# A change to a kernel

A Trainium2 kernel in raw Bass. Each change is traced through the code before it is run; then its result is given, and at the end why.

## The inputs

The reference program's inputs, by name, type and shape:

~~~text
L0_attn_a_x: float32 [1, 2048, 128]
L0_attn_a_Wq: float32 [128, 128]
L0_attn_a_bq: float32 [128]
L0_attn_a_Wk: float32 [128, 128]
L0_attn_a_bk: float32 [128]
L0_attn_a_Wv: float32 [128, 128]
L0_attn_a_bv: float32 [128]
L0_attn_a_Wo: float32 [128, 128]
L0_attn_a_bo: float32 [128]
L0_attn_a_projection: float32 [16, 32, 8]
L0_attn_b_Wq: float32 [128, 128]
L0_attn_b_bq: float32 [128]
L0_attn_b_Wk: float32 [128, 128]
L0_attn_b_bk: float32 [128]
L0_attn_b_Wv: float32 [128, 128]
L0_attn_b_bv: float32 [128]
L0_attn_b_Wo: float32 [128, 128]
L0_attn_b_bo: float32 [128]
L0_attn_b_g: float32 [16]
L0_attn_b_Wg1: float32 [64, 128]
L0_attn_b_bg1: float32 [64]
L0_attn_b_Wg2: float32 [16, 64]
L0_attn_b_bg2: float32 [16]
L0_ffn_prototypes: float32 [32, 128]
L0_ffn_B: float32 [32, 16, 128]
L0_ffn_A: float32 [32, 128, 16]
L0_ffn_bias: float32 [32, 128]
L0_ffn_temp: float32 []
L1_attn_a_w_attn: float32 [128, 384]
L1_attn_a_w_proj: float32 [128, 128]
L1_attn_b_Wq: float32 [128, 128]
L1_attn_b_bq: float32 [128]
L1_attn_b_Wk: float32 [128, 128]
L1_attn_b_bk: float32 [128]
L1_attn_b_Wv: float32 [128, 128]
L1_attn_b_bv: float32 [128]
L1_attn_b_Wr: float32 [128, 512]
L1_attn_b_br: float32 [512]
L1_attn_b_Wo: float32 [128, 128]
L1_attn_b_bo: float32 [128]
L1_ffn_Wg: float32 [128, 8]
L1_ffn_W1: float32 [8, 128, 256]
L1_ffn_W2: float32 [8, 256, 128]
~~~

## The kernel

This version passes the check below. Parts that the changes do not touch are left out, as marked.

~~~python
from contextlib import ExitStack
import concourse.bass as bass
from concourse import mybir
ALU = mybir.AluOpType
ACT = mybir.ActivationFunctionType
AX = mybir.AxisListType.X
F32 = mybir.dt.float32
F16 = mybir.dt.float16
I32 = mybir.dt.int32
U32 = mybir.dt.uint32
P = 128
T = 2048
D = 128
NT = T // P
TPC = 4
NC = NT // TPC
CT = TPC * P
H = 16
DH = D // H
NF = 32
HID = D // 2
NP = 32
RANK = 16
RD = 32
E = 8
FF = 256
FB = FF // P
BITS = 30
CAP = T // E
HG = 4
VW = DH + 1
LN_EPS = 1e-5
RROW = 3 * (RD + DH)
S_COS = 64.0
S_PHI = 64.0
S_ROT = 8.0
class Steps:
    def __init__(self, eng, sem):
        self.eng, self.sem = eng, sem
        self.base, self.n, self.reg, self.per = 0, 0, None, 0
    def done(self, ins):
        self.mark(ins)
        self.wait()
    def mark(self, ins):
        ins.then_inc(self.sem, 1)
        self.n += 1
    def wait(self):
        v = self.base + self.n
        self.eng.wait_ge(self.sem, v if self.reg is None else self.reg * self.per + v)
    def enter(self, reg, per):
        self.reg, self.per, self.base, self.n = reg, per, self.base + self.n, 0
    def leave(self, times):
        assert self.n == self.per, (self.n, self.per)
        self.base, self.n, self.reg = self.base + self.per * times, 0, None
def hybrid_kernel(nc, A, out, n_sub=8):
    ctx = ExitStack()
    with ctx:
        def sb(name, shape, dt=F32):
            return ctx.enter_context(nc.sbuf_tensor(name, shape, dt))
        def sem(name):
            return ctx.enter_context(nc.semaphore(name))
        banks = ctx.enter_context(nc.psum_tensor("banks", [P, 8, 512], F32))
        ps = [banks[:, i, :] for i in range(8)]
        X = sb("X", [P, NT, D])
# ... lines 65 to 71 left out
        ident = sb("ident", [P, P])
# ... lines 73 to 76 left out
        BIG = sb("BIG", [P, 2 * H * T], F16)
        W4K = sb("W4K", [P, 8, 512])
        big32 = BIG[:, :].bitcast(F32)
        def big_words(kib, *shape):
            size = 1
            for x in shape:
                size *= x
            flat = big32[:, int(kib * 256):int(kib * 256) + size]
            names = "abcd"[:len(shape)]
            return flat.rearrange("p (" + " ".join(names) + ") -> p " + " ".join(names), **dict(zip(names[1:], shape[1:])))
# ... lines 87 to 112 left out
        probs = sb("probs", [P, 2, HG, 512])
# ... lines 114 to 116 left out
        KQ = BIG[:, 0:4 * 2 * T].rearrange("p (g a t) -> p g a t", g=HG, a=2)
# ... lines 118 to 120 left out
        RQ = BIG[:, 0:H * T].rearrange("p (h t) -> p h t", h=H)
        RK = BIG[:, H * T:2 * H * T].rearrange("p (h t) -> p h t", h=H)
        vgrp = W4K[:, 0:4, :].rearrange("p a (t h w) -> p (a t) h w", h=HG, w=32)
        osb = W4K[:, 4, :]
        oden = sb("oden", [P, HG * 4])
        OT = sb("OT", [P, 17, 4, HG * DH])
# ... lines 127 to 258 left out
        scores_ready = sem("scores_ready")
        exp_done = sem("exp_done")
        pv_done = sem("pv_done")
        os_clear = sem("os_clear")
        os_ready = sem("os_ready")
        oT_psum = sem("oT_psum")
        oT_taken = sem("oT_taken")
# ... lines 266 to 305 left out
        def col(ap, n):
            return ap.unsqueeze(len(ap.shape)).broadcast_to([*ap.shape, n])
        def rep(ap, n):
            return ap.unsqueeze(1).broadcast_to([ap.shape[0], n, *ap.shape[1:]])
# ... lines 310 to 331 left out
            def load_experts(s):
                sp.wait_ge(var_ready, s + 1)
                sp.dma_start(m_w1, A["m_w1"].rearrange("e d f -> d e f")).then_inc(wm_in, 16)
                sp.dma_start(m_w2.rearrange("p e b o -> p (e b) o"),
                             A["m_w2"].rearrange("e (b p) o -> p (e b) o", p=P)).then_inc(wm_in, 16)
            def spread_queries(n):
                sp.wait_ge(qz_clear, 1)
                with sp.Fori(0, NC) as c:
                    sp.wait_ge(kq_ready, c * 4 + (16 * n + 4))
                    for j in range(HG):
                        rows = slice(32 * j, 32 * j + 32)
                        sp.dma_start(Qz[rows, j:H:HG, bass.ds(c * CT, CT)],
                                     KQ[rows, :, 0, bass.ds(c * CT, CT)]).then_inc(qz_ready, 16)
# ... lines 345 to 371 left out
        WA_IN = 16 * (4 + H)
        WF_IN = 16 * 5
        WB_IN = 16 * 8
        WC_IN = 16 * 2
        WM_IN = 16
        WR_IN = 16 * 6
        assert (S_ROT * S_ROT).is_integer()
        @block.gpsimd
        def _(pool):
            pool.memset(a_proj[:, :], 0.0).then_inc(consts, 1)
            pool.memset(ident[:, :], 0.0).then_inc(pool_step, 1)
            pool.memset(ident16[:, :], 0.0).then_inc(pool_step, 1)
            pool.wait_ge(pool_step, 2)
            for m in (ident, ident16):
                pool.affine_select(out=m[:, :], in_=m[:, :], compare_op=ALU.not_equal, fill=1.0, base=0,
                                   pattern=[[-1, P]], channel_multiplier=1).then_inc(consts, 1)
            pool.memset(ones[:, :], 1.0).then_inc(consts, 1)
            pool.memset(vaug[:, :, :, :], 1.0).then_inc(consts, 1)
            pool.memset(kvblk[:, :, :], 0.0).then_inc(consts, 1)
            pool.iota(iota_n[:, :], [[1, NP]], base=0, channel_multiplier=0,
                      allow_small_or_imprecise_dtypes=True).then_inc(consts, 1)
            pool.iota(desc[:, :], [[-1, E]], base=E, channel_multiplier=0,
                      allow_small_or_imprecise_dtypes=True).then_inc(consts, 1)
            for m in (causal, below, blockm):
                pool.memset(m[:, :] if m is not blockm else m[:, :, :], 1.0).then_inc(pool_step, 1)
            pool.wait_ge(pool_step, 5)
            pool.affine_select(out=causal[:, :], in_=causal[:, :], compare_op=ALU.is_ge, fill=0.0, base=0,
                               pattern=[[1, P]], channel_multiplier=-1).then_inc(consts, 1)
            pool.affine_select(out=below[:, :], in_=below[:, :], compare_op=ALU.is_gt, fill=0.0, base=0,
                               pattern=[[1, P]], channel_multiplier=-1).then_inc(consts, 1)
            pool.affine_select(out=blockm[:, :, :], in_=blockm[:, :, :], compare_op=ALU.is_ge, fill=0.0, base=0,
                               pattern=[[-DH, H], [0, VW]], channel_multiplier=1).then_inc(pool_step, 1)
            pool.wait_ge(pool_step, 6)
            pool.affine_select(out=blockm[:, :, :], in_=blockm[:, :, :], compare_op=ALU.is_ge, fill=0.0, base=DH - 1,
                               pattern=[[DH, H], [0, VW]], channel_multiplier=-1).then_inc(consts, 1)
            pool.memset(Qz.bitcast(F32), 0.0).then_inc(qz_clear, 1)
            def group_values(n):
                pool.memset(osb, 1.0).then_inc(os_clear, 1)
                pool.memset(vgrp, 0.0).then_inc(os_clear, 1)
                pool.wait_ge(os_clear, 2 * n + 2)
                with pool.Fori(0, HG) as g:
                    pool.wait_ge(pv_done, g * (NC * NT) + (HG * NC * NT * n + 1))
                    pool.tensor_copy(vgrp[:, :, :, 0:VW], vaug[:, :, bass.ds(g * HG, HG), :]).then_inc(vgrp_ready, 1)
            if n_sub > 2:
                pool.wait_ge(v_ready, NC)
                group_values(0)
            if n_sub > 4:
                with pool.Fori(0, NT) as t:
                    pool.wait_ge(tqT_psum, t + 1)
                    pool.wait_ge(cadd_psum, t + 1)
                    pool.wait_ge(v_ready, 2 * NC)
                    pool.tensor_copy(tq[:, :], phq[:, bass.ds(t, 1), :].rearrange("p a d -> p (a d)")).then_inc(staged, 1)
                    pool.tensor_copy(tk[:, :], phk[:, bass.ds(t, 1), :].rearrange("p a d -> p (a d)")).then_inc(staged, 1)
            pool.sem_inc(xall_ready, 1)
            def keep_tokens(s, n):
                with pool.Fori(0, NC) as c:
                    pool.wait_ge(xT_ready, c + (NC * s + 1))
                    pool.tensor_copy(xall[:, bass.ds(c * CT, CT)], xnT[:, :]).then_inc(xall_ready, 1)
            if n_sub > 5:
                keep_tokens(5, 0)
            if n_sub > 6:
                pool.wait_ge(v_ready, 3 * NC)
                pool.wait_ge(m16_ready, 2)
                group_values(1)
            if n_sub > 7:
                keep_tokens(7, 1)
        CONSTS = 11
        @block.tensor
        def _(pe):
            def front(s, c):
                pe.wait_ge(xn_ready, c + (NC * s + 1))
                for t in range(TPC):
                    mm = pe.transpose(ps[0][:, t * P:(t + 1) * P], xn[:, t, :], ident[:, :])
                mm.then_inc(xT_psum, 1)
                pe.wait_ge(xT_ready, c + (NC * s + 1))
            def project_out(n, w, src, c):
                pe.wait_ge(attT_ready, c + (n + 1))
                for t in range(TPC):
                    mm = pe.matmul(ps[1][:, t * P:(t + 1) * P], src[:, t * P:(t + 1) * P], w, start=True, stop=True)
                mm.then_inc(out_psum, 1)
            def att_transposed(n, c):
                pe.wait_ge(att_ready, c + (n + 1))
                for t in range(TPC):
                    mm = pe.transpose(ps[0][:, t * P:(t + 1) * P], att[:, t, :], ident[:, :])
                mm.then_inc(attT_psum, 1)
            pe.wait_ge(consts, CONSTS)
            pe.wait_ge(wa_in, WA_IN)
            def project_qkv(w):
                for t in range(TPC):
                    for j in range(3):
                        mm = pe.matmul(ps[2 + j][:, t * P:(t + 1) * P], xnT[:, t * P:(t + 1) * P],
                                       w[:, j * D:(j + 1) * D], start=True, stop=True)
                mm.then_inc(qkv_psum, 1)
            def transpose_cos(n, c):
                pe.wait_ge(stack_ready, c + (NC * n + 1))
                for g in range(HG):
                    if g >= 2:
                        pe.wait_ge(kq_ready, c * HG + (NC * HG * n + g - 1))
                    for a, stack in enumerate((cos_q, cos_k)):
                        for t in range(TPC):
                            mm = pe.transpose(ps[5 + g % 2].bitcast(F16)[:, a * CT + t * P:a * CT + (t + 1) * P],
                                              stack[:, t * H + g * HG:t * H + (g + 1) * HG, :].rearrange("p h w -> p (h w)"),
                                              ident16[:, :])
                    mm.then_inc(stackT_psum, 1)
                pe.wait_ge(kq_ready, c * HG + (NC * HG * n + HG))
            def attend(n, keys, queries):
                def scores(g, qc, i, kt):
                    for half in range(2):
                        pe.wait_ge(exp_done, i * (2 * NT) + (2 * NT * HG * NC * n + 2 * kt + half + 1))
                        for j in (2 * half, 2 * half + 1):
                            mm = pe.matmul(ps[j], keys(g, j, kt), queries(g, j, qc), start=True, stop=True)
                        mm.then_inc(scores_ready, 1)
                def chunk(g, qc, more):
                    i = g * NC + qc
                    for kt in range(NT):
                        if kt < NT - 1:
                            scores(g, qc, i, kt + 1)
                        elif more:
                            scores(g, qc + 1, i + 1, 0)
                        pe.wait_ge(exp_done, i * (2 * NT) + (2 * NT * HG * NC * n + 2 * kt + 2 + 2))
                        if kt == 0:
                            pe.wait_ge(os_ready, i + (HG * NC * n + 1))
                            pe.wait_ge(vgrp_ready, g + (HG * n + 1))
                        for j in range(HG):
                            mm = pe.matmul(ps[4][32 * j:32 * j + 32, :], vgrp[:, kt, j, :], probs[:, kt % 2, j, :],
                                           start=(kt == 0), stop=(kt == NT - 1))
                        mm.then_inc(pv_done, 1)
                        if kt in (2, 3, 4, 5):
                            b = kt - 2
                            if b == 0:
                                pe.wait_ge(oT_taken, i + ((HG * NC + 1) * n + 1))
                            mm = pe.transpose(ps[5][:, b * P:(b + 1) * P], osb[:, b * P:(b + 1) * P], ident[:, :])
                            if b == 3:
                                mm.then_inc(oT_psum, 1)
                with pe.Fori(0, HG) as g:
                    scores(g, 0, g * NC, 0)
                    with pe.Fori(0, NC - 1) as qc:
                        chunk(g, qc, True)
                    chunk(g, NC - 1, False)
                pe.wait_ge(os_ready, HG * NC * (n + 1) + 1)
                pe.wait_ge(oT_taken, (HG * NC + 1) * n + HG * NC + 1)
                for b in range(4):
                    mm = pe.transpose(ps[5][:, b * P:(b + 1) * P], osb[:, b * P:(b + 1) * P], ident[:, :])
                mm.then_inc(oT_psum, 1)
            pe.sem_inc(pv_done, 1)
            with pe.Fori(0, NC) as c:
                front(0, c)
                project_qkv(a_wqkv)
                pe.wait_ge(qkn_ready, c + 1)
                for j in range(2):
                    for t in range(TPC):
                        mm = pe.transpose(ps[5 + j][:, t * P:(t + 1) * P], qk[:, j, t * P:(t + 1) * P], ident[:, :])
                mm.then_inc(qkT_psum, 1)
                pe.wait_ge(qkT_ready, c + 1)
                for r in range(8):
                    if r >= 3:
                        pe.wait_ge(feat_done, c * 8 + (r - 2))
                    if r < 4:
                        mm = pe.matmul(ps[2 + r % 3][:, :], qkT[:, 1, r * P:(r + 1) * P], a_proj[:, :], start=True, stop=True)
                    else:
                        f = r - 4
                        mm = pe.matmul(ps[2 + r % 3][:, :], a_proj[:, f * P:(f + 1) * P], qkT[:, 0, :], start=True, stop=True)
                    mm.then_inc(feat_psum, 1)
                pe.wait_ge(feat_done, c * 8 + 8)
                for f in range(4):
                    for t in range(TPC):
                        mm = pe.matmul(ps[7][:, f * HG * VW:(f + 1) * HG * VW], feat_k[:, t, f * P:(f + 1) * P],
                                       att_v[:, t, f * HG:(f + 1) * HG, :], start=(t == 0), stop=(t == TPC - 1))
                mm.then_inc(kv_psum, 1)
            pe.wait_ge(kvblk_ready, 1)
            for c in range(NC):
                for t in range(TPC):
                    for f in range(4):
                        mm = pe.matmul(ps[2][:, f * HG * VW:(f + 1) * HG * VW] if t == 0 else
                                       ps[2 + t][:, f * HG * VW:(f + 1) * HG * VW],
                                       feat_q[:, f, (c * TPC + t) * P:(c * TPC + t + 1) * P], kvblk[:, f, :],
                                       start=True, stop=True)
                mm.then_inc(att_psum, 1)
                att_transposed(0, c)
                project_out(0, a_wo[:, :], attT, c)
            def proto_layer(s, k):
                with pe.Fori(0, NC) as c:
                    front(s, c)
                    for t in range(TPC):
                        mm = pe.matmul(ps[1][:, t * NP:(t + 1) * NP], xnT[:, t * P:(t + 1) * P], f_proto[:, :],
                                       start=True, stop=True)
                    mm.then_inc(xp_psum, 1)
                    for t in range(TPC):
                        mm = pe.matmul(ps[2 + t][:, :], xnT[:, t * P:(t + 1) * P], f_B[:, :], start=True, stop=True)
                    mm.then_inc(h_psum, 1)
                    for t in range(TPC):
                        pe.wait_ge(hw_ready, c * TPC + (NT * k + t + 1))
                        if t >= 2:
                            pe.wait_ge(hwT_ready, c * TPC + (NT * k + t - 1))
                        for f in range(4):
                            mm = pe.transpose(ps[6 + t % 2][:, f * P:(f + 1) * P], hw[:, t, f * P:(f + 1) * P], ident[:, :])
                        mm.then_inc(hwT_psum, 1)
                    for t in range(TPC):
                        mm = pe.transpose(ps[0][0:NP, t * P:(t + 1) * P], wgt[:, t, :], ident[:, :])
                    mm.then_inc(hwT_psum, 1)
                    pe.wait_ge(hwT_ready, c * TPC + (NT * k + TPC))
                    pe.wait_ge(wgtT_ready, c + (NC * k + 1))
                    for t in range(TPC):
                        for f in range(4):
                            pe.matmul(ps[1][:, t * P:(t + 1) * P], hwT[:, t, f * P:(f + 1) * P], f_A[:, f, :],
                                      start=(f == 0), stop=False)
                        mm = pe.matmul(ps[1][:, t * P:(t + 1) * P], wgtT[:, t * P:(t + 1) * P], f_bias[:, :],
                                       start=False, stop=True)
                    mm.then_inc(y_psum, 1)
            pe.wait_ge(wf_in, WF_IN)
            pe.wait_ge(sq_ready, 1)
            pe.matmul(ps[7][:, 0:NP], ones[:, :], u2[:, 0, :], start=True, stop=True).then_inc(p2_psum, 1)
            proto_layer(1, 0)
            if n_sub > 2:
                pe.wait_ge(wb_in, WB_IN)
                with pe.Fori(0, NC) as c:
                    front(2, c)
                    pe.matmul(ps[7][0:HID, :], b_wg1[:, :], xnT[:, :], start=True, stop=True).then_inc(gate_psum, 1)
                    project_qkv(b_wqkv)
                    transpose_cos(0, c)
                pe.wait_ge(gmean_ready, 1)
                pe.matmul(ps[7][:, 0:1], b_wg2[:, :], gmean[:, :], start=True, stop=True).then_inc(glogit_psum, 1)
                pe.wait_ge(qz_ready, 16 * HG * NC)
                pe.wait_ge(os_clear, 2)
                attend(0, lambda g, j, kt: KQ[:, bass.ds(g, 1), 1, kt * P:(kt + 1) * P].rearrange("p a t -> p (a t)"),
                       lambda g, j, qc: Qz[:, bass.ds(g * HG + j, 1), bass.ds(qc * CT, CT)].rearrange("p a t -> p (a t)"))
                pe.wait_ge(wo_ready, 1)
                with pe.Fori(0, NC) as c:
                    att_transposed(NC, c)
                    project_out(NC, b_wo[:, :], attT, c)
            if n_sub > 3:
                proto_layer(3, 1)
            pe.sem_inc(tqT_psum, 1)
            pe.sem_inc(cadd_psum, 1)
            if n_sub > 4:
                pe.wait_ge(wc_in, WC_IN)
# ... lines 608 to 612 left out
                with pe.Fori(0, NT) as t:
# ... lines 614 to 616 left out
                    for h in range(H):
                        g, j = h // HG, h % HG
                        mm = pe.matmul(ps[g][:, j * P:(j + 1) * P], KQ[:, g, 1, here], Qz[:, h, here], start=True, stop=True)
                    mm.then_inc(cs_psum, 1)
                    pe.wait_ge(staged, 2 * t + 2)
                    pe.wait_ge(cstate_ready, t + 1)
                    pe.transpose(ps[5][:, 0:P], tq, ident[:, :]).then_inc(tqT_psum, 1)
                    pe.matmul(ps[6][:, 0:H * VW], tk, v_here.rearrange("p h v -> p (h v)"), start=True,
                              stop=True).then_inc(cadd_psum, 1)
                    pe.wait_ge(tqT_ready, t + 1)
                    pe.matmul(ps[7][:, 0:H * VW], tqT, cstate.rearrange("p h v -> p (h v)"), start=True, stop=True)
                    pe.wait_ge(amask_ready, t + 2)
                    for h in range(H):
                        mm = pe.matmul(ps[7][:, h * VW:(h + 1) * VW], amask[:, h, :], v_here[:, h, :], start=False, stop=True,
                                       skip_group_check=True)
                    mm.then_inc(co_psum, 1)
                with pe.Fori(0, NC) as c:
                    att_transposed(2 * NC, c)
                    project_out(2 * NC, c_wo[:, :], attT, c)
            def experts(s, n):
                with pe.Fori(0, NC) as c:
                    front(s, c)
                    for t in range(TPC):
                        mm = pe.matmul(ps[1][:, t * E:(t + 1) * E], xnT[:, t * P:(t + 1) * P], m_wg[:, :], start=True, stop=True)
                    mm.then_inc(logit_psum, 1)
                rounds = BITS * n + n
                with pe.Fori(0, BITS) as r:
                    pe.wait_ge(count_in, r + (rounds + 1))
                    pe.matmul(ps[1][:, 0:E], ones[:, :], cnt[:, :], start=True, stop=True).then_inc(count_psum, 1)
                pe.wait_ge(count_in, rounds + BITS + 1)
                pe.matmul(ps[1][:, 0:E], ones[:, :], cnt[:, :], start=True, stop=True).then_inc(count_psum, 1)
                pe.wait_ge(tie_in, n + 1)
                flat = "p t e -> p (t e)"
                pe.matmul(ps[2][:, 0:NT * E], below[:, :], tie.rearrange(flat), start=True, stop=False)
                pe.matmul(ps[2][:, 0:NT * E], ones[:, :], ra.rearrange(flat), start=False, stop=True).then_inc(rank_psum, 1)
                pe.wait_ge(wm_in, WM_IN + 32 * (n + 1))
                pe.wait_ge(xall_ready, NC * (n + 1) + 1)
                pe.wait_ge(gate_ready, n + 1)
                with pe.Fori(0, NC) as c:
                    u = c * E
                    def hidden(e):
                        pe.wait_ge(hid_ready, u + (NC * E * n + e + 1))
                        for f in range(FB):
                            mm = pe.matmul(ps[2 + 2 * (e % 2) + f], m_w1[:, e, f * P:(f + 1) * P], xall[:, bass.ds(c * CT, CT)],
                                           start=True, stop=True)
                        mm.then_inc(hid_psum, 1)
                    hidden(0)
                    for e in range(E):
# ... lines 665 to 672 left out
                        mm.then_inc(ye_psum, 1)
            pe.sem_inc(ye_psum, 2)
            if n_sub > 5:
                experts(5, 0)
            pe.sem_inc(rT_psum, 8)
            if n_sub > 6:
                pe.wait_ge(wr_in, WR_IN)
                with pe.Fori(0, NC) as c:
                    front(6, c)
                    project_qkv(r_wqkv)
                    for t in range(TPC):
                        pe.wait_ge(r_taken, c * TPC + (t + 1))
                        pe.matmul(ps[5 + t % 2], xnT[:, t * P:(t + 1) * P], r_wr[:, :], start=True, stop=True).then_inc(r_psum, 1)
                        pe.wait_ge(rstack_ready, c * TPC + (t + 1))
                        for v in range(4):
# ... lines 688 to 694 left out
                with pe.Fori(0, H) as h:
                    with pe.Fori(0, NT // 2) as tp:
                        for b in range(2):
                            pe.wait_ge(mcopy_ready, h * NT + tp * 2 + (b + 1))
                            pe.wait_ge(mfold_ready, h * NT + tp * 2 + (b + 1))
                            for k in range(4):
                                mm = pe.matmul(ps[4 * b + (k + 1) % 4], RQ[:, bass.ds(h, 1), bass.ds(tp * (2 * P) + b * P, P)].rearrange("p a t -> p (a t)"),
                                               RK[:, bass.ds(h, 1), k * CT:(k + 1) * CT].rearrange("p a t -> p (a t)"), start=True, stop=True)
                            mm.then_inc(mscore_psum, 1)
                pe.wait_ge(max_ready, H * NT + 2)
                for a in range(2):
                    mm = pe.transpose(ps[5][:, a * P:(a + 1) * P], mx[:, 8 * a:8 * a + 8, :].rearrange("p h t -> p (h t)"), ident[:, :])
                mm.then_inc(mT_psum, 1)
                pe.wait_ge(mrow_ready, 32)
                pe.wait_ge(os_clear, 4)
                attend(1, lambda g, j, kt: RK[:, bass.ds(g * HG + j, 1), kt * P:(kt + 1) * P].rearrange("p a t -> p (a t)"),
                       lambda g, j, qc: RQ[:, bass.ds(g * HG + j, 1), bass.ds(qc * CT, CT)].rearrange("p a t -> p (a t)"))
                with pe.Fori(0, NC) as c:
                    att_transposed(3 * NC, c)
# ... lines 714 to 717 left out
        def _(act):
            def stats(s):
                act.wait_ge(var_ready, s + 1)
                act.activation(std[:, :], var[:, :], ACT.Sqrt).then_inc(std_ready, 1)
            def front(s, c):
                act.wait_ge(xT_psum, c + (NC * s + 1))
                act.activation(xnT[:, :], ps[0][:, :], ACT.Copy).then_inc(xT_ready, 1)
            def att_out(n, c):
                act.wait_ge(attT_psum, c + (n + 1))
                act.activation(attT[:, :], ps[0][:, :], ACT.Copy).then_inc(attT_ready, 1)
# ... lines 728 to 730 left out
                act.wait_ge(qk_norm2, c + 1)
                act.activation(nrm[:, :], n2[:, :], ACT.Sqrt).then_inc(qk_norm, 1)
                act.wait_ge(qkT_psum, c + 1)
                act.activation(qkT[:, 0, :], ps[5][:, :], ACT.Copy).then_inc(act_step, 1)
                act.activation(qkT[:, 1, :], ps[6][:, :], ACT.Copy).then_inc(qkT_ready, 1)
            for c in range(NC):
                att_out(0, c)
            def proto_layer(s, k):
                stats(s)
                with act.Fori(0, NC) as c:
                    front(s, c)
                    act.wait_ge(top_ready, c + (NC * k + 1))
                    act.activation(dist[:, :, :], top8[:, :, 0:2], ACT.Sqrt, scale=-1.0).then_inc(dist_ready, 1)
                    act.wait_ge(ddif_ready, c + (NC * k + 1))
                    act.activation(e2[:, :], ddif[:, :], ACT.Exp, scale=invt[:, 0:1]).then_inc(e2_ready, 1)
                    for t in range(TPC):
                        act.wait_ge(hwT_psum, c * (TPC + 1) + ((NC * (TPC + 1)) * k + t + 1))
                        act.activation(hwT[:, t, :], ps[6 + t % 2][:, :], ACT.Copy).then_inc(hwT_ready, 1)
                    act.wait_ge(hwT_psum, c * (TPC + 1) + ((NC * (TPC + 1)) * k + TPC + 1))
                    act.activation(wgtT[:, :], ps[0][0:NP, :], ACT.Copy).then_inc(wgtT_ready, 1)
            proto_layer(1, 0)
            def take_cos(n, c):
                for g in range(HG):
                    act.wait_ge(stackT_psum, c * HG + (NC * HG * n + g + 1))
                    act.activation(KQ[:, g, :, bass.ds(c * CT, CT)],
                                   ps[5 + g % 2].bitcast(F16).rearrange("p (a t) -> p a t", a=2), ACT.Copy).then_inc(kq_ready, 1)
            def attend(n, scale):
                with act.Fori(0, HG * NC) as i:
                    for kt in range(NT):
                        if kt >= 2:
                            act.wait_ge(pv_done, i * NT + (NT * HG * NC * n + kt))
                        for half in range(2):
                            act.wait_ge(scores_ready, i * (2 * NT) + (2 * NT * HG * NC * n + 2 * kt + half + 1))
                            act.activation(probs[:, kt % 2, 2 * half:2 * half + 2, :], banks[:, 2 * half:2 * half + 2, :],
                                           ACT.Exp, scale=scale).then_inc(exp_done, 1)
            def project_out(n):
                with act.Fori(0, NC) as c:
                    att_out(n, c)
            act.sem_inc(exp_done, 2)
            if n_sub > 2:
                stats(2)
                with act.Fori(0, NC) as c:
                    front(2, c)
                    act.wait_ge(gate_psum, c + 1)
                    act.activation(cz[0:HID, 0, :], ps[7][0:HID, :], ACT.Gelu, bias=b_bg1[:, 0:1],
                                   accum_out=gsum[:, bass.ds(c, 1)]).then_inc(gate_taken, 1)
                    act.wait_ge(qk_norm2, c + (NC + 1))
                    act.activation(nrm[:, :], n2[:, :], ACT.Sqrt).then_inc(qk_norm, 1)
                    take_cos(0, c)
                act.wait_ge(glogit_psum, 1)
                act.wait_ge(gneg_ready, 1)
                act.activation(gexp[:, 0:1], ps[7][:, 0:1], ACT.Exp, scale=-1.0, bias=gneg[:, 0:1]).then_inc(act_step, 1)
                act.activation(gexp[:, 1:2], b_gcol[:, 0:1], ACT.Exp, scale=-1.0).then_inc(gexp_ready, 1)
                attend(0, 1.0 / (S_COS * S_COS * DH ** 0.5))
                project_out(NC)
            if n_sub > 3:
                proto_layer(3, 1)
            if n_sub > 4:
                stats(4)
                with act.Fori(0, NC) as c:
                    front(4, c)
                    act.wait_ge(cmin_ready, c + 1)
                    act.activation(ce, cz, ACT.Exp).then_inc(cexp_ready, 1)
                    take_cos(1, c)
                with act.Fori(0, NT) as t:
# ... lines 796 to 798 left out
            def experts(s, n):
                stats(s)
                with act.Fori(0, NC) as c:
                    act.wait_ge(xall_ready, c + (NC * n + 1))
                    front(s, c)
                act.wait_ge(lexp_in, n + 1)
                act.activation(rb, ra, ACT.Exp).then_inc(lexp_ready, 1)
                with act.Fori(0, NC) as c:
                    for e in range(E):
                        act.wait_ge(hid_psum, c * E + (NC * E * n + e + 1))
                        act.wait_ge(ye_psum, c * E + (NC * E * n + e + 1))
                        act.activation(hid[:, e % 2, :, :], banks[:, 2 + 2 * (e % 2):4 + 2 * (e % 2), :], ACT.Gelu).then_inc(hid_ready, 1)
            act.sem_inc(hid_ready, 2)
            act.sem_inc(rT_act, 2)
            act.sem_inc(mcopy_ready, 2)
            if n_sub > 5:
                experts(5, 0)
            if n_sub > 6:
# ... lines 817 to 824 left out
                with act.Fori(0, H) as h:
                    with act.Fori(0, NT // 2) as tp:
                        for b in range(2):
                            act.wait_ge(mscore_psum, h * NT + tp * 2 + (b + 1))
                            act.wait_ge(max_ready, h * NT + tp * 2 + (b + 1))
                            act.activation(mcopy[:, b, 1:4, :], banks[:, 4 * b + 1:4 * b + 4, :], ACT.Copy,
                                           scale=1.0 / (S_ROT * S_ROT)).then_inc(mcopy_ready, 1)
                attend(1, 1.0 / (S_ROT * S_ROT * (DH + RD) ** 0.5))
                project_out(3 * NC)
# ... lines 834 to 836 left out
        def _(dve):
            steps = Steps(dve, dve_step)
            def stats(s):
                for t in range(NT):
                    ins = dve.bn_stats(stat6[:, t, :], X[:, t, :])
                steps.done(ins)
                half = 1.0 / 2
                dve.tensor_tensor(tmpa[:, :], stat6[:, :, 1], stat6[:, :, 4], ALU.add).then_inc(dve_step, 1)
                dve.tensor_tensor(tmpb[:, :], stat6[:, :, 1], stat6[:, :, 4], ALU.subtract).then_inc(dve_step, 1)
                dve.tensor_tensor(var[:, :], stat6[:, :, 2], stat6[:, :, 5], ALU.add).then_inc(dve_step, 1)
                steps.n += 3
                steps.wait()
                dve.tensor_scalar(mean[:, :], tmpa[:, :], half, None, ALU.mult).then_inc(dve_step, 1)
                dve.scalar_tensor_tensor(tmpb[:, :], tmpb[:, :], 0.25, tmpb[:, :], ALU.mult, ALU.mult).then_inc(dve_step, 1)
                dve.tensor_scalar(var[:, :], var[:, :], 1.0 / D, LN_EPS, ALU.mult, ALU.add).then_inc(dve_step, 1)
# ... lines 852 to 856 left out
            def front(s, c):
                for t in range(TPC):
                    ins = dve.tensor_scalar(xn[:, t, :], X[:, bass.ds(c * TPC + t, 1), :].rearrange("p a d -> p (a d)"),
                                            mean_at(c, t), rstd_at(c, t), ALU.subtract, ALU.mult)
                ins.then_inc(xn_ready, 1)
            def carry():
                dve.memset(scrap[:, :], 0.0)
            def mean_at(c, t):
                return mean[:, bass.ds(c * TPC + t, 1)]
            def rstd_at(c, t):
                return rstd[:, bass.ds(c * TPC + t, 1)]
            def x_chunk(c):
                return X[:, bass.ds(c * TPC, TPC), :]
            def b4(ap):
                return ap.rearrange("p (t d) -> p t d", t=TPC)
# ... lines 872 to 876 left out
            def take_qkv(n, c, bias, v):
                dve.wait_ge(qkv_psum, c + (NC * n + 1))
                for j in range(2):
                    steps.mark(dve.tensor_tensor(b4(qk[:, j, :]), b4(ps[2 + j]), rep(bias[:, j * D:(j + 1) * D], TPC), ALU.add))
                steps.mark(dve.tensor_tensor(v[:, :, :, 0:DH], ps[4].rearrange("p (t h d) -> p t h d", t=TPC, h=H),
                                             rep(bias[:, 2 * D:3 * D], TPC).rearrange("p t (h d) -> p t h d", h=H), ALU.add))
                steps.wait()
            def head_norms(n, c, op, guard):
                steps.done(dve.tensor_tensor(qk_sq, qk, qk, ALU.mult))
                dve.tensor_reduce(n2[:, :], qk_sq.rearrange("p a (g d) -> p (a g) d", d=DH), AX, ALU.add).then_inc(qk_norm2, 1)
                dve.wait_ge(qk_norm, c + (NC * n + 1))
                steps.done(dve.tensor_scalar(nrm[:, :], nrm[:, :], guard, None, op))
                steps.done(dve.reciprocal(nrm[:, :], nrm[:, :]))
                return dve.tensor_tensor(qk.rearrange("p a (g d) -> p (a g) d", d=DH), qk.rearrange("p a (g d) -> p (a g) d", d=DH),
                                         col(nrm[:, :], DH), ALU.mult)
            def stack_cos(q, k, scale):
                halves = cos_q.rearrange("p g (r d) -> p g r d", d=DH), cos_k.rearrange("p g (r d) -> p g r d", d=DH)
                for a, src in enumerate((q, k)):
                    high = halves[a][:, :, 0:2, :] if a == 0 else halves[a][:, :, 0:3:2, :]
                    low = halves[a][:, :, 2 - a, :]
                    src = src.rearrange("p (g d) -> p g d", d=DH)
                    steps.done(dve.tensor_scalar(high, src.unsqueeze(2).broadcast_to([P, TPC * H, 2, DH]), scale, None, ALU.mult))
                    ins = dve.scalar_tensor_tensor(low, src, scale, halves[a][:, :, 0, :], ALU.mult, ALU.subtract)
                    if a == 0:
                        steps.mark(ins)
                ins.then_inc(stack_ready, 1)
            with dve.Fori(0, NC) as c:
# ... lines 904 to 907 left out
                for r in range(8):
                    dve.wait_ge(feat_psum, c * 8 + (r + 1))
                    dst = feat_k[:, r, :] if r < 4 else feat_q[:, r - 4, bass.ds(c * CT, CT)]
                    dve.tensor_scalar(dst, ps[2 + r % 3][:, :], 0.0, 0.1, ALU.max, ALU.add).then_inc(feat_done, 1)
                dve.wait_ge(kv_psum, c + 1)
# ... lines 913 to 921 left out
            def add_out(n, c, bias, psum, ready):
                dve.wait_ge(ready, c + (n + 1))
                steps.done(dve.tensor_tensor(x_chunk(c), b4(psum), x_chunk(c), ALU.add))
                if bias is not None:
                    steps.done(dve.tensor_tensor(x_chunk(c), x_chunk(c), rep(bias, TPC), ALU.add))
# ... lines 927 to 947 left out
            def proto_layer(s, k):
                stats(s)
                with dve.Fori(0, NC) as c:
                    steps.enter(c, 19)
                    front(s, c)
                    dve.wait_ge(xn_ready, c + (NC * s + 1))
                    xsq = u_sq
                    steps.done(dve.tensor_tensor(xsq, xn[:, :, :], xn[:, :, :], ALU.mult))
                    steps.done(dve.tensor_reduce(x2[:, :], xsq, AX, ALU.add))
                    steps.done(dve.tensor_tensor(u2[:, :, :], rep(p2b[:, :], TPC), col(x2[:, :], NP), ALU.add))
                    dve.wait_ge(xp_psum, c + (NC * k + 1))
                    steps.done(dve.scalar_tensor_tensor(nd2[:, :, :], ps[1][:, 0:TPC * NP].rearrange("p (t n) -> p t n", n=NP), 2.0,
                                                        u2[:, :, :], ALU.mult, ALU.subtract))
                    steps.done(dve.tensor_scalar(nd2[:, :, :], nd2[:, :, :], 0.0, None, ALU.min))
                    carry()
                    for t in range(TPC):
                        steps.mark(dve.max(out=top8[:, t, :], in_=nd2[:, t, :]))
                    steps.wait()
                    carry()
                    for t in range(TPC):
                        steps.mark(dve.max_index(idx8[:, t, :], top8[:, t, :], nd2[:, t, :]))
                    steps.wait()
                    dve.tensor_copy(idxf[:, :, :], idx8[:, :, :]).then_inc(top_ready, 1)
                    dve.wait_ge(dist_ready, c + (NC * k + 1))
                    dve.tensor_tensor(ddif[:, :], dist[:, :, 0], dist[:, :, 1], ALU.subtract).then_inc(ddif_ready, 1)
                    dve.wait_ge(e2_ready, c + (NC * k + 1))
                    steps.done(dve.tensor_scalar(w1[:, :], e2[:, :], 1.0, None, ALU.add))
                    steps.done(dve.reciprocal(w1[:, :], w1[:, :]))
                    steps.done(dve.tensor_tensor(w2[:, :], w1[:, :], e2[:, :], ALU.mult))
                    for t in range(TPC):
                        dve.tensor_scalar(wa[:, t, :], iota_n[:, :], idxf[:, t, 0:1], w1[:, t:t + 1], ALU.is_equal, ALU.mult)
                        ins = dve.tensor_scalar(wb[:, t, :], iota_n[:, :], idxf[:, t, 1:2], w2[:, t:t + 1], ALU.is_equal, ALU.mult)
                    steps.done(ins)
                    steps.done(dve.tensor_tensor(wgt[:, :, :], wa[:, :, :], wb[:, :, :], ALU.add))
                    dve.wait_ge(h_psum, c + (NC * k + 1))
                    for t in range(TPC):
                        dve.tensor_tensor(hw[:, t, :].rearrange("p (n r) -> p n r", r=RANK),
                                          ps[2 + t][:, :].rearrange("p (n r) -> p n r", r=RANK),
                                          col(wgt[:, t, :], RANK), ALU.mult).then_inc(hw_ready, 1)
                    add_out(NC * k, c, None, ps[1][:, :], y_psum)
                steps.leave(NC)
            proto_layer(1, 0)
            def attend(n):
                def normalised(slot):
                    o = ps[5].rearrange("p (b j w) -> p b j w", b=4, j=HG)
                    steps.done(dve.reciprocal(oden[:, :].rearrange("p (b j) -> p b j", b=4), o[:, :, :, DH]))
                    dve.tensor_tensor(slot.rearrange("p b (j d) -> p b j d", d=DH), o[:, :, :, 0:DH],
                                      col(oden[:, :].rearrange("p (b j) -> p b j", b=4), DH), ALU.mult).then_inc(oT_taken, 1)
                with dve.Fori(0, HG * NC) as i:
                    steps.enter(i, 1)
                    dve.wait_ge(oT_psum, i + ((HG * NC + 1) * n + 1))
                    normalised(OT[:, bass.ds(i, 1), :, :].rearrange("p a b w -> p (a b) w"))
                    dve.wait_ge(pv_done, i * NT + (NT * HG * NC * n + NT + 1))
                    dve.tensor_copy(osb, ps[4]).then_inc(os_ready, 1)
                steps.leave(HG * NC)
                dve.wait_ge(oT_psum, (HG * NC + 1) * (n + 1))
                normalised(OT[:, HG * NC, :, :])
                dve.wait_ge(oT_taken, (HG * NC + 1) * (n + 1) + 1)
            def project_attention(n, bias, by_token=False):
                with dve.Fori(0, NC) as c:
                    steps.enter(c, 2 if bias is not None else 1)
                    if by_token:
                        dve.tensor_copy(att[:, :, :], otm[:, bass.ds(c * TPC, TPC), :]).then_inc(att_ready, 1)
                    else:
                        dve.tensor_copy(att[:, :, :].rearrange("p b (g w) -> p g b w", g=HG),
                                        OT[:, 1:17, :, :].rearrange("p (g q) b w -> p g q b w", q=NC)[:, :, bass.ds(c, 1), :, :]
                                        .rearrange("p g a b w -> p g (a b) w")).then_inc(att_ready, 1)
                    add_out(n, c, bias, ps[1], out_psum)
                steps.leave(NC)
            dve.sem_inc(os_ready, 1)
            dve.sem_inc(oT_taken, 1)
            if n_sub > 2:
                dve.wait_ge(wb_in, WB_IN)
                stats(2)
                for m in (cos_q, cos_k):
                    steps.done(dve.memset(m[:, :, 3 * DH:32], 0.0))
                dve.tensor_scalar(gneg[:, :], b_gcol[:, 1:2], -1.0, None, ALU.mult).then_inc(gneg_ready, 1)
                with dve.Fori(0, NC) as c:
                    steps.enter(c, 10)
                    front(2, c)
                    take_qkv(1, c, b_bqkv, vaug[:, bass.ds(c * TPC, TPC), :, :])
# ... lines 1029 to 1044 left out
            for credit, n in ((amask_ready, 1), (ye_taken, 2), (max_ready, 2), (mfold_ready, 2), (r_taken, 2)):
                dve.sem_inc(credit, n)
            if n_sub > 4:
                stats(4)
# ... lines 1049 to 1051 left out
                with dve.Fori(0, NC) as c:
                    steps.enter(c, 6)
                    front(4, c)
                    dve.wait_ge(qkv_psum, c + (2 * NC + 1))
                    dve.tensor_scalar(cz, banks[:, 2:4, :], 0.0, None, ALU.min).then_inc(cmin_ready, 1)
                    here = bass.ds(c * TPC, TPC)
                    steps.mark(dve.tensor_copy(vaug[:, here, :, 0:DH], ps[4].rearrange("p (t h d) -> p t h d", t=TPC, h=H)))
# ... lines 1059 to 1065 left out
                with dve.Fori(0, NT) as t:
                    steps.enter(t, 3)
                    dve.wait_ge(cs_psum, t + 1)
                    dve.scalar_tensor_tensor(amask, banks[:, 0:4, :].rearrange("p g (j q) -> p (g j) q", j=HG),
                                             1.0 / (S_PHI * S_PHI), rep(causal[:, :], H), ALU.mult, ALU.mult).then_inc(amask_ready, 1)
                    dve.wait_ge(cadd_psum, t + 2)
# ... lines 1072 to 1081 left out
                steps.leave(NT)
                project_attention(2 * NC, None, by_token=True)
            def experts(s, n):
                stats(s)
# ... lines 1086 to 1100 left out
                def count(r):
                    steps.wait()
                    dve.tensor_reduce(cnt[:, :], gt.rearrange("p t e -> p e t"), AX, ALU.add).then_inc(count_in, 1)
                    dve.wait_ge(count_psum, r + (rounds + 1))
# ... lines 1105 to 1161 left out
            if n_sub > 6:
# ... lines 1163 to 1169 left out
                R = RD
# ... lines 1171 to 1217 left out
_SHAPE = (1, T, D)
N_SUB = 8
def kernel(**inputs):
# ... lines 1221 to 1259 left out
    A = {k[3:]: nc.dram_tensor(k, v.shape, mybir.dt.from_np(v.dtype), kind="ExternalInput").ap() for k, v in arrays.items()}
    out = nc.dram_tensor("out", [T, D], F32, kind="ExternalOutput").ap()
# ... lines 1262 to 1265 left out
~~~

## The check

Each version is built for the chip and then run in the instruction-level simulator with its race detector on. The run must end, and the outputs must be finite and agree with the reference within bounds. A version can fail by a data race, a semaphore race, a deadlock, NaN or inf, wrong values, a read of memory that it has not written, or a refusal by the build. The simulator fills memory that was never written with NaN and refuses most reads of bytes that still belong to an earlier tile.

## Change 1, to the kernel above

~~~diff
--- before.py
+++ after.py
@@ -410,7 +410,7 @@
                 pool.memset(vgrp, 0.0).then_inc(os_clear, 1)
                 pool.wait_ge(os_clear, 2 * n + 2)
                 with pool.Fori(0, HG) as g:
-                    pool.wait_ge(pv_done, g * (NC * NT) + (HG * NC * NT * n + 1))
+                    pool.wait_ge(pv_done, g * (NC * NT) + (HG * NC * NT * n + 2))
                     pool.tensor_copy(vgrp[:, :, :, 0:VW], vaug[:, :, bass.ds(g * HG, HG), :]).then_inc(vgrp_ready, 1)
             if n_sub > 2:
                 pool.wait_ge(v_ready, NC)
@@ -475,45 +475,54 @@
                     mm.then_inc(stackT_psum, 1)
                 pe.wait_ge(kq_ready, c * HG + (NC * HG * n + HG))
             def attend(n, keys, queries):
-                def scores(g, qc, i, kt):
-                    for half in range(2):
-                        pe.wait_ge(exp_done, i * (2 * NT) + (2 * NT * HG * NC * n + 2 * kt + half + 1))
-                        for j in (2 * half, 2 * half + 1):
-                            mm = pe.matmul(ps[j], keys(g, j, kt), queries(g, j, qc), start=True, stop=True)
-                        mm.then_inc(scores_ready, 1)
+                U = 2 * NT
+                def scores(g, qc, i, u):
+                    pe.wait_ge(exp_done, i * U + (U * HG * NC * n + u + (0 if u >= 3 else (1, 1, -1)[u])))
+                    for j in range(2):
+                        head = 2 * (u % 2) + j
+                        mm = pe.matmul(ps[2 * (u % 3) + j], keys(g, head, u // 2), queries(g, head, qc), start=True, stop=True)
+                    mm.then_inc(scores_ready, 1)
                 def chunk(g, qc, more):
                     i = g * NC + qc
                     for kt in range(NT):
-                        if kt < NT - 1:
-                            scores(g, qc, i, kt + 1)
-                        elif more:
-                            scores(g, qc + 1, i + 1, 0)
-                        pe.wait_ge(exp_done, i * (2 * NT) + (2 * NT * HG * NC * n + 2 * kt + 2 + 2))
+                        if kt < NT - 2:
+                            ahead = (2 * kt + 3, 2 * kt + 4)
+                        elif kt == NT - 2:
+                            ahead = (2 * kt + 3,)
+                        else:
+                            ahead = ()
+                        for u in ahead:
+                            scores(g, qc, i, u)
+                        if kt == NT - 1 and more:
+                            for u in range(3):
+                                scores(g, qc + 1, i + 1, u)
+                        pe.wait_ge(exp_done, i * U + (U * HG * NC * n + 2 * kt + 2 + 2))
                         if kt == 0:
                             pe.wait_ge(os_ready, i + (HG * NC * n + 1))
                             pe.wait_ge(vgrp_ready, g + (HG * n + 1))
                         for j in range(HG):
-                            mm = pe.matmul(ps[4][32 * j:32 * j + 32, :], vgrp[:, kt, j, :], probs[:, kt % 2, j, :],
+                            mm = pe.matmul(ps[6][32 * j:32 * j + 32, :], vgrp[:, kt, j, :], probs[:, kt % 2, j, :],
                                            start=(kt == 0), stop=(kt == NT - 1))
                         mm.then_inc(pv_done, 1)
                         if kt in (2, 3, 4, 5):
                             b = kt - 2
                             if b == 0:
                                 pe.wait_ge(oT_taken, i + ((HG * NC + 1) * n + 1))
-                            mm = pe.transpose(ps[5][:, b * P:(b + 1) * P], osb[:, b * P:(b + 1) * P], ident[:, :])
+                            mm = pe.transpose(ps[7][:, b * P:(b + 1) * P], osb[:, b * P:(b + 1) * P], ident[:, :])
                             if b == 3:
                                 mm.then_inc(oT_psum, 1)
                 with pe.Fori(0, HG) as g:
-                    scores(g, 0, g * NC, 0)
+                    for u in range(3):
+                        scores(g, 0, g * NC, u)
                     with pe.Fori(0, NC - 1) as qc:
                         chunk(g, qc, True)
                     chunk(g, NC - 1, False)
                 pe.wait_ge(os_ready, HG * NC * (n + 1) + 1)
                 pe.wait_ge(oT_taken, (HG * NC + 1) * n + HG * NC + 1)
                 for b in range(4):
-                    mm = pe.transpose(ps[5][:, b * P:(b + 1) * P], osb[:, b * P:(b + 1) * P], ident[:, :])
+                    mm = pe.transpose(ps[7][:, b * P:(b + 1) * P], osb[:, b * P:(b + 1) * P], ident[:, :])
                 mm.then_inc(oT_psum, 1)
-            pe.sem_inc(pv_done, 1)
+            pe.sem_inc(pv_done, 2)
             with pe.Fori(0, NC) as c:
                 front(0, c)
                 project_qkv(a_wqkv)
@@ -755,14 +764,16 @@
                     act.activation(KQ[:, g, :, bass.ds(c * CT, CT)],
                                    ps[5 + g % 2].bitcast(F16).rearrange("p (a t) -> p a t", a=2), ACT.Copy).then_inc(kq_ready, 1)
             def attend(n, scale):
-                with act.Fori(0, HG * NC) as i:
-                    for kt in range(NT):
-                        if kt >= 2:
-                            act.wait_ge(pv_done, i * NT + (NT * HG * NC * n + kt))
-                        for half in range(2):
-                            act.wait_ge(scores_ready, i * (2 * NT) + (2 * NT * HG * NC * n + 2 * kt + half + 1))
-                            act.activation(probs[:, kt % 2, 2 * half:2 * half + 2, :], banks[:, 2 * half:2 * half + 2, :],
-                                           ACT.Exp, scale=scale).then_inc(exp_done, 1)
+                with act.Fori(0, HG) as g:
+                    for qc in range(NC):
+                        i = g * NC + qc
+                        for kt in range(NT):
+                            act.wait_ge(pv_done, i * NT + (NT * HG * NC * n + kt + 1))
+                            for half in range(2):
+                                u = 2 * kt + half
+                                act.wait_ge(scores_ready, i * (2 * NT) + (2 * NT * HG * NC * n + u + 1))
+                                act.activation(probs[:, kt % 2, 2 * half:2 * half + 2, :],
+                                               banks[:, 2 * (u % 3):2 * (u % 3) + 2, :], ACT.Exp, scale=scale).then_inc(exp_done, 1)
             def project_out(n):
                 with act.Fori(0, NC) as c:
                     att_out(n, c)
@@ -989,7 +1000,7 @@
             proto_layer(1, 0)
             def attend(n):
                 def normalised(slot):
-                    o = ps[5].rearrange("p (b j w) -> p b j w", b=4, j=HG)
+                    o = ps[7].rearrange("p (b j w) -> p b j w", b=4, j=HG)
                     steps.done(dve.reciprocal(oden[:, :].rearrange("p (b j) -> p b j", b=4), o[:, :, :, DH]))
                     dve.tensor_tensor(slot.rearrange("p b (j d) -> p b j d", d=DH), o[:, :, :, 0:DH],
                                       col(oden[:, :].rearrange("p (b j) -> p b j", b=4), DH), ALU.mult).then_inc(oT_taken, 1)
@@ -997,8 +1008,8 @@
                     steps.enter(i, 1)
                     dve.wait_ge(oT_psum, i + ((HG * NC + 1) * n + 1))
                     normalised(OT[:, bass.ds(i, 1), :, :].rearrange("p a b w -> p (a b) w"))
-                    dve.wait_ge(pv_done, i * NT + (NT * HG * NC * n + NT + 1))
-                    dve.tensor_copy(osb, ps[4]).then_inc(os_ready, 1)
+                    dve.wait_ge(pv_done, i * NT + (NT * HG * NC * n + NT + 2))
+                    dve.tensor_copy(osb, ps[6]).then_inc(os_ready, 1)
                 steps.leave(HG * NC)
                 dve.wait_ge(oT_psum, (HG * NC + 1) * (n + 1))
                 normalised(OT[:, HG * NC, :, :])
~~~

### Trace

1. The hunks, in order.
 - Pool `group_values`: the `pv_done` wait constant goes from +1 to +2.
 - PE `scores`: the unit is now u = 2*kt+half, on bank pair `2*(u % 3)` (banks 0 to 5), with a new `exp_done` constant.
 - PE `chunk`: scores run three units ahead; PV moves from bank 4 to 6, osb transposes from 5 to 7.
 - PE prologue and tail: three units are issued per group; the final transposes go to bank 7; the `pv_done` credit goes from 1 to 2.
 - ACT `attend`: loops g and qc; `pv_done` is waited on for every kt; reads pair u%3.
 - DVE `attend`: reads `ps[7]` and `ps[6]`; its `pv_done` constant goes from +1 to +2.

2. Credit bookkeeping. `pe.sem_inc(pv_done, 2)` makes the value 2 + PVs done.
 - Pool waits for g*64 + 256n + 2, so all PVs of earlier groups are finished before `vgrp` is rewritten. At g=1, n=0 that is 66, or 64 PVs.
 - DVE waits for 16i + 256n + 18, so 16(i+1) PVs are finished before `ps[6]` is copied.
 - ACT waits for 16i + kt + 1 (+256n), so 16i + kt - 1 PVs are done: everything through tile kt-2.
 All printed readers agree with the new credit. The printed increments are all PE's, in one stream, so no other producer can meet these waits.

3. Is the probs slot free when ACT writes it? Slot kt%2 was last read by PV kt-2. At kt=0 of chunk i the wait requires 16i-1 PVs, through kt=14 of the previous chunk, the last reader of slot 0. At kt=1 it requires 16i, through kt=15, the last reader of slot 1. In the first chunk the values 1 and 2 are met by the credit. The explicit waits at kt=0 and 1 matter because scores of the next chunk are issued before PV 15; `i * NT + (... + kt + 1)` closes the hazard.

4. Is the score bank pair free when PE writes it? `exp_done` is 2 + exps done.
 - For u>=3 the wait is i*32+u, so u-2 exps of this chunk are done, including unit u-3, the previous user of pair u%3. Examples: u=3 needs 1 exp (unit 0); u=17 needs 15 (unit 14); u=31 needs 29 (unit 28).
 - The chunk seam is irregular, since 32 is not a multiple of 3. Unit 29 used pair 2, 30 used pair 0, 31 used pair 1.
 - u=0 on pair 0 waits for i*32+1: 32i-1 exps, through unit 30. Correct.
 - u=1 on pair 1 waits for i*32+2: 32i exps, through unit 31. Correct.
 - u=2 on pair 2 needs unit 29, or i*32; it waits for i*32+1, one stronger.
 At i=0 these are 1, 2, 1 against the credit 2, so all pass. For n=1 the base is 512, exactly the 16*32 exps of the first call.

5. Does every unit get issued once and in order? The prologue gives 0, 1, 2. kt=0 gives 3, 4; kt=1 gives 5, 6; kt=13 gives 29, 30; kt=14 gives 31; kt=15 gives units 0 to 2 of the next chunk when `more`. The last qc passes False and the next g issues its own three. ACT consumes units in the same order, with `scores_ready` at i*32+u+1. PE writes `2 * (u % 3) + j` with head `2 * (u % 2) + j`; ACT reads banks `2*(u%3):2*(u%3)+2` into heads 2*half to 2*half+1. These match.

6. Deadlock question, PE ahead of ACT. At kt, unit 2kt+3 needs exps through 2kt, and 2kt+4 through 2kt+1. These belong to tile kt and need PV kt-2, already issued. Their scores were issued at kt-1 or before. At kt=15, next unit 1 needs exp 31, which needs PV 13: issued. PV 15 then waits for the same exp 31. Next-chunk exp units 2 and 3 need PV 15, which waits on neither. At kt=0, units 3 and 4 need exps 0 and 1, which need only PV 14 of the prior chunk. A group's `vgrp_ready` needs only earlier groups' PVs. No cycle appears.

7. PV and the output. PV kt waits for 2kt+4, both halves done. PV 0 of chunk i waits `os_ready` i+1, so i copies of `ps[6]` are finished; a `start` there cannot meet the DVE read. Transposes into `ps[7]` begin after `oT_taken` i+1, after the previous normalisation. DVE overwrites `osb` only after `oT_psum`. Banks 6 and 7 are in no score pair, so accumulation bits stay separate; the four PV groups sit in different quadrants, which the Trainium skill's PSUM page calls independent.

8. First use of banks 4 to 7 in attend(0). Bank 4 was read by `take_qkv`, whose `steps.wait()` precedes `stack_ready`, which PE awaited. Banks 5 and 6 were read by `take_cos`, and PE waits for the final `kq_ready`. Bank 7 is the new suspicion: `gexp` reads `ps[7][:, 0:1]`, and PE awaits no `gexp_ready`. The transpose comes at kt=2, after PE waited for `exp_done` 8, six exps, all behind `gexp` on ACT. The PSUM page states ScalarE's queue is strict FIFO, so that read has finished.

9. First use in attend(1). mscore filled all eight banks; ACT reads 4b+1 to 4b+3. PE waits `max_ready` H*NT+2, the last tile. The DVE lines behind it are left out, so their exact order is not seen, though the mscore loop itself reuses these banks through `mcopy_ready` and `mfold_ready`. Bank 5 also holds the mx transpose, now overwritten at unit 2 rather than at kt=2; `pe.wait_ge(mrow_ready, 32)` stands before it, and its unseen producer appears downstream of that transpose.

10. Leaving attend. PE waits for the last `os_ready` and `oT_taken`; the final transposes are read before DVE's last `oT_taken` wait, and `att_ready` follows. Later users of banks 6 and 7 come after that.

11. Legality: matmul outputs each stay in one bank, and ACT's two-bank read has the former shape. `(1, 1, -1)[u]` is indexed only for u<3. The ACT index g*NC+qc is affine in one register.

12. Forecast: no fault found. The riskiest access is the seam write of units 0 to 2 into reused pairs, closed by the constants 1, 2, 1 in the `exp_done` wait. The remaining doubt is the unseen order behind `mrow_ready` and `max_ready`. A pass is expected.

Verdict before the run: it passes the check (chance of passing: 90 in 100).

### Result

The version passed the check.

## Why change 1 passed

A near version failed with a data race:

~~~text
RaceCondition: Single-core race (core 0)
WRITE(probs) without proper synchronization with prior op READ(probs) which is PE instruction #829, but this WRITE is only synchronized with PE instructions through #828.
Prior Instruction I-1208 :  PE Matmult wait:S[exp_done]>=R[PE_tmp_1205] out=[dt.float32@banks_set+3072:[[4096, 32], [1, 512]]] in=[dt.float32@probs_set+2048:[[4096, 128], [1, 512]], dt.float32@W4K_set+1920:[[4096, 128], [1, 32]]] start_tensor_calc=False stop_tensor_calc=True tile_size=(128, 32) tile_position=(0, 0) 
[cut]
~~~

From that version to this one:

~~~diff
--- before.py
+++ after.py
@@ -411,5 +411,5 @@
                 pool.wait_ge(os_clear, 2 * n + 2)
                 with pool.Fori(0, HG) as g:
-                    pool.wait_ge(pv_done, g * (NC * NT) + (HG * NC * NT * n + 1))
+                    pool.wait_ge(pv_done, g * (NC * NT) + (HG * NC * NT * n + 2))
                     pool.tensor_copy(vgrp[:, :, :, 0:VW], vaug[:, :, bass.ds(g * HG, HG), :]).then_inc(vgrp_ready, 1)
             if n_sub > 2:
@@ -523,5 +523,5 @@
                     mm = pe.transpose(ps[7][:, b * P:(b + 1) * P], osb[:, b * P:(b + 1) * P], ident[:, :])
                 mm.then_inc(oT_psum, 1)
-            pe.sem_inc(pv_done, 1)
+            pe.sem_inc(pv_done, 2)
             with pe.Fori(0, NC) as c:
                 front(0, c)
@@ -769,6 +769,5 @@
                         i = g * NC + qc
                         for kt in range(NT):
-                            if kt >= 2:
-                                act.wait_ge(pv_done, i * NT + (NT * HG * NC * n + kt))
+                            act.wait_ge(pv_done, i * NT + (NT * HG * NC * n + kt + 1))
                             for half in range(2):
                                 u = 2 * kt + half
@@ -1010,5 +1009,5 @@
                     dve.wait_ge(oT_psum, i + ((HG * NC + 1) * n + 1))
                     normalised(OT[:, bass.ds(i, 1), :, :].rearrange("p a b w -> p (a b) w"))
-                    dve.wait_ge(pv_done, i * NT + (NT * HG * NC * n + NT + 1))
+                    dve.wait_ge(pv_done, i * NT + (NT * HG * NC * n + NT + 2))
                     dve.tensor_copy(osb, ps[6]).then_inc(os_ready, 1)
                 steps.leave(HG * NC)
~~~

The easiest break is at the seam between two chunks. At `kt == NT - 1` PE issues units 0, 1 and 2 of the next chunk before PV 15. Unit 2 is kt=1, half 0, so its exp writes probs slot 1, heads 0 and 1, while PV 15 still has to read slot 1.

The near version waited on `pv_done` only under `if kt >= 2:`. At kt=1 it had only `scores_ready`, and that does not cover PV 15.

Its message fits. `banks_set+3072` is bank 6, `probs_set+2048` is slot 1, head 0, and `W4K_set+1920` is 15*128, so the reader #829 is PV 15's first matmul. The write reaches only #828. The write itself is not named; it is likely unit 2's exp.

Here ACT waits `i * NT + (NT * HG * NC * n + kt + 1)` at every kt. With `pe.sem_inc(pv_done, 2)`, kt=1 demands 16i PVs (n=0), so PV 15 has finished. At i=0 the wait of 2 is met by the credit.

In the original kernel no such wait was needed: kt=1's scores were issued after the previous chunk's PV 15, and the Trainium skill's TensorE page has matmuls complete in program order. The deciding rule, that a slot is rewritten only after its last reader, comes from the message and the code.

On a chip. No chip run of this version is shown, and a pass in the simulator leaves that open.

The trace in hindsight. The forecast was right. Step 3 decided it: it found the early issue before PV 15 and the wait that covers it.

One phrase there is too wide: "explicit waits at kt=0 and 1 matter". Only kt=1 needs it; unit 0 is issued after PV 14, slot 0's last reader, so `scores_ready` already orders kt=0.

The counts of steps 2 and 4 to 8 hold on recount: wait constants 1, 2, 1 at the seam, six exps at `exp_done` 8, no cycle.

Step 9 rested on left-out lines behind `max_ready` and `mrow_ready`. Step 8's bank 4 argument also rests on an unprinted call order between `take_qkv` and `stack_cos`. The pass settles both for the checker. Step 8 takes finish order from a FIFO queue, which the page does not state outright.

To carry over. When score matmuls are issued further ahead of the matmul that consumes their buffer, check at the chunk seam whether the buffer's writer still waits for the last reader, since issue order alone may have protected it before.
